# A change to a kernel

A Trainium2 kernel in raw Bass. Each change is traced through the code before it is run; then its result is given, and at the end why.

## The inputs

From the reference program:

~~~python
kernel_name = 'mk_recurrent_d1_jaxref_r8_281d79'
~~~

The reference program's inputs, by name, type and shape:

~~~text
L0_attn_x: float32 [16, 256, 128]
L0_attn_Wq: float32 [128, 128]
L0_attn_Aq: float32 [128, 8]
L0_attn_Bq: float32 [8, 128]
L0_attn_Wk: float32 [128, 128]
L0_attn_Ak: float32 [128, 8]
L0_attn_Bk: float32 [8, 128]
L0_attn_Wv: float32 [128, 128]
L0_attn_Av: float32 [128, 8]
L0_attn_Bv: float32 [8, 128]
L0_attn_Wp: float32 [128, 128]
L0_ffn_W1: float32 [8, 128, 512]
L0_ffn_b1: float32 [8, 512]
L0_ffn_W2: float32 [8, 512, 128]
L0_ffn_b2: float32 [8, 128]
L0_ffn_Wr: float32 [128, 8]
L0_ffn_br: float32 [8]
~~~

## The kernel

This version passes the check below. Parts that the changes do not touch are left out, as marked.

~~~python
from contextlib import ExitStack
import numpy as np
import concourse.bass as bass
import concourse.mybir as mybir
F32 = mybir.dt.float32
BF16 = mybir.dt.bfloat16
I32 = mybir.dt.int32
U32 = mybir.dt.uint32
ALU = mybir.AluOpType
ACT = mybir.ActivationFunctionType
AX = mybir.AxisListType
P = 128
NB, T, D = 16, 256, 128
NT = NB * T // P
H, DH = 16, 8
NP = H // 2
BLK = 64
NBLK = T // BLK
RANK = 8
LORA_SCALE = 16 / RANK
E, HID = 8, 512
VL = BLK + E
NC_H = HID // P
WE = HID + NC_H * D + NC_H
WB = WE + 2 * NC_H
SLOT_TILES = (NB * T + E * (P - 1)) // P
EPS = 1e-5
LN_GROUPS = (slice(0, NT // 4), slice(NT // 4, NT // 2), slice(NT // 2, NT))
NEG = -1e30
PLACES_Q = (slice(0, 3), slice(3, 6, 2), slice(4, 5))
PLACES_K = (slice(2, 5), slice(0, 6, 5), slice(1, 2))
TERMS = 6
CONST_ROW = 48
MAX_ROW = 54
LOADS = 4
UNITS = ([(3, (p, p + 1)) for p in range(0, NP, 2)] + [(2, (p, p + 1)) for p in range(0, NP, 2)]
         + [(1, tuple(range(p, p + 4))) for p in (0, 4)] + [(0, tuple(range(NP)))])
NU = len(UNITS)
PV_AFTER = {1: (0, 1), 3: (2, 3), 5: (4, 5), 7: (6, 7), 8: (8,), 9: (9,), 10: (10,)}
NPV = len(PV_AFTER)
BESIDE = NB - 6
EARLY_UNITS = {b: [(m // NU, m % NU) for m in range(2 * NU * n // (NB - BESIDE), 2 * NU * (n + 1) // (NB - BESIDE))]
               for n, b in enumerate(range(BESIDE, NB))}
CHOSEN = NB - 4
XT_GROUPS = [(0, 3)] + [(t, t + 4) for t in range(3, SLOT_TILES, 4)]
XS_LOADS = ((0, 1), (1, 3), (3, len(XT_GROUPS)))
TURNS = SLOT_TILES // 3
EXPERTS_AFTER, GATE_STEP, GATE_TILES = 4, 5, 2
GATE_CHUNKS = {GATE_STEP + c: (GATE_TILES * c, GATE_TILES * (c + 1)) for c in range(8)} | {13: (16, 20), 14: (20, 28), 15: (28, 32)}
GATHERED = {i: min(4 * (i - EXPERTS_AFTER + 1), NT) for i in range(EXPERTS_AFTER, NB)}
GATE_PIECES = (7, 8, 9, 10)
GATE_STEPS = list(GATE_CHUNKS)
GATE_OF = {n: c for c, (n0, n1) in enumerate(GATE_CHUNKS.values()) for n in range(n0, n1)}
RESIDUAL_STEP = [max(b + 2, GATE_STEPS[GATE_OF[2 * b + 1]]) for b in range(NB)]
def program(nc, x, w_dense, lora, br, w_experts, const_f32, const_bf16, q_const_rows, k_const_rows, out):
    x_tiles = x.rearrange("b (j p) d -> p (b j) d", p=P)
    out_tiles = out.rearrange("b (j p) d -> p (b j) d", p=P)
    qk_dram = nc.dram_tensor("qk_parts", [NB, 2, TERMS, P, T], BF16).ap()
    xs_dram = nc.dram_tensor("sorted_rows", [SLOT_TILES * P, D], F32).ap()
    y_dram = nc.dram_tensor("expert_rows", [SLOT_TILES * P, D], F32).ap()
    const_bf16, q_const_rows, k_const_rows = (a.bitcast(BF16) for a in (const_bf16, q_const_rows, k_const_rows))
    ctx = ExitStack()
    with ctx:
        def sb(name, shape, dt=F32):
            return ctx.enter_context(nc.sbuf_tensor(name, shape, dt))
        def sem(name):
            return ctx.enter_context(nc.semaphore(name))
        bank = [ctx.enter_context(nc.psum_tensor(f"bank{i}", [P, 512], F32)) for i in range(8)]
        cf = sb("cf", [P, 2 * P + 64])
        ident_f = cf[:, 0:P]
        ones_f = cf[:, P:2 * P]
        iota8 = cf[:, 2 * P:2 * P + 8]
        iota_tile = cf[0:1, 2 * P + 8:2 * P + 8 + SLOT_TILES]
        of_half = cf[:, 2 * P + 50:2 * P + 52]
        cb = sb("cb", [P, 2 * BLK + 3 * P], BF16)
        mask_qk = cb[:, 0:BLK]
        mask_kq = cb[:, BLK:2 * BLK]
        ident_b = cb[:, 2 * BLK:2 * BLK + P]
        before_b = cb[:, 2 * BLK + P:2 * BLK + 2 * P]
        ones_b = cb[:, 2 * BLK + 2 * P:2 * BLK + 3 * P]
        dense = sb("dense", [P, 4 * P + E])
        w_raw = dense[:, 0:3 * P].rearrange("p (n d) -> p n d", n=3)
        wp_sb = dense[:, 3 * P:4 * P]
        wr_sb = dense[:, 4 * P:4 * P + E]
        w_eff = sb("w_eff", [P, 2, P])
        w_v = sb("w_v", [P, 2, BLK + E])
        w_v_flat = w_v[:, :, :].rearrange("p a x -> p (a x)")
        lora_sb = sb("lora_sb", [RANK, 7 * P])
        lora_a, lora_b = (lora_sb[:, 3 * n * P:3 * (n + 1) * P].rearrange("p (n d) -> p n d", n=3) for n in range(2))
        b2_sb = lora_sb[:, 6 * P:7 * P]
        br_sb = sb("br_sb", [P, E])
        zeros = sb("zeros", [P, D])
        x_all = sb("x_all", [P, NT, D])
        xn_all = sb("xn_all", [P, NT, D])
        v_all = sb("v_all", [P, NB, NBLK, NP, DH])
        s_all = v_all[:, :, :, :, :].rearrange("p b n h d -> p (b n h d)").rearrange("p (t d) -> p t d", d=D)
        stats = sb("stats", [P, NT, 6])
        ln = sb("ln", [P, 8, NT])
        rstd, nmr = sb("rstd", [P, NT]), sb("nmr", [P, NT])
        xn_slot = sb("xn_slot", [P, 2, 2, D])
        xnT_slot = sb("xnT_slot", [P, 2, T])
        w_slots = sb("w_slots", [P, 3, WB])
        w_slot = [w_slots[:, r] for r in range(3)]
        slots_flat = w_slots[:, :, :].rearrange("p r f -> p (r f)")
# ... lines 105 to 140 left out
        names = """weights_in x_in0 x_in1 x_in2 x_in3 zero_src zeros_out lora_ps w_eff_done experts_in
            crelu c_mm c_row_done c_bc_ps c_bc_done stats_done var_done std_done dve_seq ln_done
            xn_done xn_kept xT_ps xT_done qk_ps lg_ps part1_done rem_done part2_done part3_done v_done lg_done
            qk1_out0 qk1_out1 qk2_out0 qk2_out1 qk3_out0 qk3_out1 const_rows_in diag_zero vd_zero vd_one onehot_done rank_ps slots_done tile_expert_done scattered
            qd_ks_in0 qd_ks_in1 qs_kd_in0 qs_kd_in1 max_in0 max_in1 s_ps max_done mT_ps nmax1 nmax_r nmax2 nmax3 nmaxT_done
# ... lines 146 to 148 left out
        S = {n: sem(n) for n in names}
        def wait(eng, name, value):
            if not isinstance(value, int) or value > 0:
                eng.wait_ge(S[name], value)
        def lens(unit):
            n, pairs = UNITS[unit]
            return n, pairs, BLK * (n + 1)
        def attention_steps(body, eng, experts=None):
            body(0, 0, False)
            with eng.Fori(0, EXPERTS_AFTER // 2) as k:
                body(k * 2 + 1, 1, False)
                body(k * 2 + 2, 0, False)
            if experts:
                experts()
            with eng.Fori(EXPERTS_AFTER // 2, 6) as k:
                body(k * 2 + 1, 1, True)
                body(k * 2 + 2, 0, True)
            for i in (13, 14, 15):
                body(i, i % 2, i in GATE_CHUNKS)
        def has(i, low, high):
            return not isinstance(i, int) or low <= i <= high
        def projection_steps(turn, project, eng, statistics=None, beside=None):
            turn(0, 0, True)
            turn(1, 1, True)
            for b in range(4):
                project(b, b % 2, b < 2)
                if b < 3:
                    turn(b + 2, b % 2, False)
                if statistics and b in (0, 3):
                    statistics(1 + b // 3)
            with eng.Fori(2, BESIDE // 2) as k:
                turn(k * 2 + 1, 1, False)
                project(k * 2, 0, False)
                turn(k * 2 + 2, 0, False)
                project(k * 2 + 1, 1, False)
            for b in range(BESIDE, NB):
                if b + 1 < NB:
                    turn(b + 1, (b + 1) % 2, False)
                project(b, b % 2, False)
                if beside:
                    for n, u in EARLY_UNITS[b]:
                        beside(n, u)
        block = ctx.enter_context(nc.Block())
        @block.sync
        def _(sp):
            for c in range(4):
                tiles = slice(c * NT // 4, (c + 1) * NT // 4)
                sp.dma_start(x_all[:, tiles, :], x_tiles[:, tiles, :]).then_inc(S[f"x_in{c}"], 16)
                if c == 1:
                    for dst, src in ((dense[:, :], w_dense), (lora_sb[:, :], lora), (cf[:, :], const_f32),
                                     (br_sb[:, :], br.partition_broadcast(P)), (cb[:, :], const_bf16)):
                        sp.dma_start(dst, src).then_inc(S["weights_in"], 16)
            stacks = ((q_plain_all, q_diag_all, q_const_rows), (k_plain_all, k_diag_all, k_const_rows))
            const_rows = [slice(64 * a + CONST_ROW, 64 * a + 64) for a in range(2)]
            for plain, diag, src in stacks:
                for a, rows in enumerate(const_rows):
                    sp.dma_start(plain[rows].rearrange("x r p t -> x (r p t)"), src[a]).then_inc(S["const_rows_in"], 16)
            def diag_const_rows():
                sp.wait_ge(S["diag_zero"], 2)
                for plain, diag, src in stacks:
                    for a, rows in enumerate(const_rows):
                        sp.dma_start(diag[rows, :, :, a].rearrange("x r p t -> x (r p) t"),
                                     src[a].rearrange("x (n t) -> x n t", t=T)).then_inc(S["const_rows_in"], 16)
            def store_parts(b, r):
                for part in range(2):
                    sp.wait_ge(S[f"part{part + 1}_done"], b + 1)
                    for s, places in enumerate((PLACES_Q, PLACES_K)):
                        dst = qk_dram[bass.ds(b, 1), s, places[part]].rearrange("o c p t -> p (o c) t")
                        copies = len(range(*places[part].indices(TERMS)))
                        sp.dma_start(dst, parts[:, r, part, s].unsqueeze(1).to_broadcast([P, copies, T])).then_inc(S[f"qk{part + 1}_out{r}"], 16)
            def load_stack(dst, diag, is_q, b, name):
                for a in range(2):
                    src = qk_dram[bass.ds(b, 1), 0 if is_q else 1, :, 64 * a:64 * a + 64].rearrange("o c x t -> (o c) x t")
                    rows = slice(64 * a, 64 * a + CONST_ROW)
                    if diag:
                        sp.dma_start(dst[rows, :, a], src).then_inc(S[name], 16)
                    else:
                        sp.dma_start(dst[rows].rearrange("r p t -> r (p t)"),
                                     src.rearrange("c (d p) t -> c d (p t)", p=NP)).then_inc(S[name], 16)
            def load_for_max(b, r):
                load_stack(q_diag[r], True, True, b, f"qd_ks_in{r}")
                load_stack(k_plain[r], False, False, b, f"qd_ks_in{r}")
            def load_for_probs(b, r):
                load_stack(q_plain[r], False, True, b, f"qs_kd_in{r}")
                load_stack(k_diag[r], True, False, b, f"qs_kd_in{r}")
            def load_max_rows(b, r):
                sp.wait_ge(S["nmaxT_done"], b + 1)
                for a in range(2):
                    rows = slice(64 * a + MAX_ROW, 64 * a + MAX_ROW + 3)
                    sp.dma_start(q_plain[r][rows], nmaxT[r][:, a * T:(a + 1) * T]).then_inc(S[f"max_in{r}"], 16)
            def store_batches(k0, k1):
                with sp.Fori(k0, k1) as k:
                    for r in range(2):
                        store_parts(k * 2 + r, r)
            store_batches(0, 2)
            diag_const_rows()
            store_batches(2, 3)
            sp.wait_ge(S["const_rows_in"], 16 * 8)
            for r in range(2):
                sp.wait_ge(S[f"qk3_out{r}"], 16)
                sp.wait_ge(S[f"qk1_out{r}"], 32)
                sp.wait_ge(S[f"qk2_out{r}"], 32)
            load_for_max(0, 0)
            store_batches(3, 5)
            load_for_max(1, 1)
            store_batches(5, 7)
            load_for_probs(0, 0)
            store_parts(NB - 2, 0)
            load_max_rows(0, 0)
            sp.wait_ge(S["qk3_out0"], 32)
            sp.wait_ge(S["qk1_out0"], 64)
            sp.wait_ge(S["qk2_out0"], 64)
            load_for_max(2, 0)
            store_parts(NB - 1, 1)
            for r in range(2):
                sp.wait_ge(S[f"qk3_out{r}"], 16 * NB // 2)
                sp.wait_ge(S[f"qk1_out{r}"], 32 * NB // 2)
                sp.wait_ge(S[f"qk2_out{r}"], 32 * NB // 2)
            def load_expert(e):
                sp.dma_start(w_all[:, bass.ds(e, 1), 0:WE].rearrange("p o f -> p (o f)"),
                             w_experts[bass.ds(e, 1)].rearrange("o p f -> (o p) f")).then_inc(S["experts_in"], 16)
            def store_out(b0, b1):
                sp.wait_ge(S["res_done"], b1)
                tiles = slice(2 * b0, 2 * b1)
                sp.dma_start(out_tiles[:, tiles, :], s_all[:, tiles, :]).then_inc(S["stored"], 16)
            def step(i, r, gate):
                if has(i, 0, 14):
                    wait(sp, "st_ps", i * NU)
                    load_for_probs(i + 1, 1 - r)
                if has(i, 0, 12):
                    sp.wait_ge(S["s_ps"], (i + 2) * NU)
                    load_for_max(i + 3, 1 - r)
                if has(i, 0, 14):
                    load_max_rows(i + 1, 1 - r)
                if isinstance(i, int) and i == 0:
                    sp.wait_ge(S["zero_src"], 1)
                    sp.dma_start(xs_dram.rearrange("(p r) d -> p r d", p=P),
                                 zeros[:, :].unsqueeze(1).to_broadcast([P, SLOT_TILES, D])).then_inc(S["zeros_out"], 16)
                if not isinstance(i, int) and not gate:
                    for n in range(2):
                        load_expert(i * 2 + n - 2)
                if isinstance(i, int) and i >= 13:
                    store_out(*{13: (0, 8), 14: (8, 10), 15: (10, 13)}[i])
            def experts():
                sp.wait_ge(S["scattered"], 16 * NT)
                rows = xs_dram.rearrange("(t p) d -> p t d", p=P)
                for c, (g0, g1) in enumerate(XS_LOADS):
                    if c == 1:
                        sp.wait_ge(S["pv_ps"], (EXPERTS_AFTER + 1) * NPV)
                    t0, t1 = XT_GROUPS[g0][0], XT_GROUPS[g1 - 1][1]
                    dst = y_slot[:, :, :] if c == 0 else xs_all[:, t0:t1, :]
                    sp.dma_start(dst, rows[:, t0:t1, :]).then_inc(S[f"xs_in{c}"], 16)
                def store_y(t, r):
                    sp.wait_ge(S["y_done"], t + 1)
                    sp.dma_start(y_dram[bass.ds(t * P, P), :], y_slot[:, r, :]).then_inc(S[f"y_out{r}"], 16)
                with sp.Fori(0, TURNS) as k:
                    for r in range(3):
                        store_y(k * 3 + r, r)
            attention_steps(step, sp, experts)
            for b in (13, 14, 15):
                store_out(b, b + 1)
            sp.wait_ge(S["stored"], 6 * 16)
        @block.gpsimd
        def _(pool):
            pool.memset(zeros[:, :], 0.0).then_inc(S["zero_src"], 1)
            for diag in (q_diag_all, k_diag_all):
                pool.memset(diag[:, :, :, :, :], 0.0).then_inc(S["diag_zero"], 1)
            for r in range(2):
                pool.memset(v_diag[r][:, :, :, :], 0.0).then_inc(S["vd_zero"], 1)
            pool.wait_ge(S["vd_zero"], 2)
            pool.wait_ge(S["weights_in"], 16 * 5)
# ... lines 320 to 322 left out
            def third_part(b, r, first):
                if not first:
                    pool.wait_ge(S[f"qk3_out{r}"], (b - r) * 8)
                pool.wait_ge(S["part2_done"], b + 1)
                pool.tensor_tensor(parts[:, r, 2], rem[:, r].rearrange("p (s t) -> p s t", s=2), parts[:, r, 1], ALU.subtract).then_inc(S["part3_done"], 1)
                pool.wait_ge(S["part3_done"], b + 1)
                pool.wait_ge(S["vd_one"], 2)
                both = qk_dram[bass.ds(b, 1)].rearrange("o s c p t -> p (o s c) t")
                first, second = PLACES_Q[2].start, TERMS + PLACES_K[2].start
                pool.dma_start(both[:, first:second + 1:second - first], parts[:, r, 2]).then_inc(S[f"qk3_out{r}"], 16)
            def spread_v(b, r):
                v = v_all[:, bass.ds(b, 1)].rearrange("p o n h d -> p (o n h) d")
                pool.tensor_tensor(v_halves[r][:, :, :, 0:DH], v.unsqueeze(2).to_broadcast([P, NBLK * NP, 2, DH]),
                                   of_half.unsqueeze(1).unsqueeze(3).to_broadcast([P, NBLK * NP, 2, DH]),
                                   ALU.mult).then_inc(S["vdiag_done"], 1)
            def beside(n, u):
                if u == NU // 2:
                    spread_v(n, n)
            projection_steps(lambda b, r, first: None, third_part, pool, None, beside)
            def scatter(tiles):
                for n in tiles:
                    pool.indirect_dma_start(xs_dram[:, :], bass.IndirectOffsetOnAxis(slot_of[:, n:n + 1], axis=0),
                                            xn_all[:, n, :], None).then_inc(S["scattered"], 16)
            def gather(tiles):
                for n in tiles:
                    pool.indirect_dma_start(y_tok[:, n, :], None, y_dram[:, :],
                                            bass.IndirectOffsetOnAxis(slot_of[:, n:n + 1], axis=0)).then_inc(S["gathered"], 16)
            def pre_gate(c):
                n0, n1 = GATE_CHUNKS[GATE_STEPS[c]]
                pool.tensor_tensor(y_tok[:, n0:n1, :], y_tok[:, n0:n1, :],
                                   c_bc[:, :].unsqueeze(1).to_broadcast([P, n1 - n0, D]), ALU.add).then_inc(S["fz"], 1)
            def gate_product(c):
                n0, n1 = GATE_CHUNKS[GATE_STEPS[c]]
                pool.wait_ge(S["fr"], len(GATE_PIECES) * (c + 1))
                pool.tensor_tensor(y_tok[:, n0:n1, :], y_tok[:, n0:n1, :],
                                   gate_e[GATE_STEPS[c] % 2][:, 0:(n1 - n0) * D].rearrange("p (j d) -> p j d", d=D), ALU.mult).then_inc(S["fg"], 1)
            def residual(b):
                tiles = slice(2 * b, 2 * b + 2)
                pool.wait_ge(S["s_done"], b + 1)
                pool.wait_ge(S["fg"], GATE_OF[2 * b + 1] + 1)
                pool.tensor_tensor(s_all[:, tiles, :], s_all[:, tiles, :], y_tok[:, tiles, :], ALU.mult).then_inc(S["fs"], 1)
                pool.wait_ge(S["fs"], b + 1)
                pool.tensor_tensor(s_all[:, tiles, :], s_all[:, tiles, :], x_all[:, tiles, :], ALU.add).then_inc(S["res_done"], 1)
            for i in range(NB):
                for b in {0: (), EXPERTS_AFTER: (i + 1, i + 2), EXPERTS_AFTER + 1: ()}.get(i, (i + 1,)):
                    if b < NB:
                        wait(pool, "pv_ps", (b - 1) * NPV)
                        spread_v(b, b % 2)
                if i == 0:
                    pool.wait_ge(S["slots_done"], 1)
                    pool.wait_ge(S["zeros_out"], 16)
                    pool.wait_ge(S["xn_kept"], NB)
                if i < EXPERTS_AFTER:
                    scatter(range(i * NT // EXPERTS_AFTER, (i + 1) * NT // EXPERTS_AFTER))
                if i == EXPERTS_AFTER:
                    pool.wait_ge(S["c_bc_done"], 1)
                    for r in range(3):
                        pool.wait_ge(S[f"y_out{r}"], 16 * TURNS)
                    gather(range(GATE_TILES))
                if i + 1 in GATE_CHUNKS:
                    pool.wait_ge(S["gathered"], 16 * GATHERED.get(i - 1, GATE_TILES))
                    pre_gate(GATE_STEPS.index(i + 1))
                if i >= EXPERTS_AFTER:
                    gather(range(GATHERED.get(i - 1, GATE_TILES), GATHERED[i]))
                if i in GATE_CHUNKS:
                    gate_product(GATE_STEPS.index(i))
                for b in range(NB):
                    if RESIDUAL_STEP[b] == i:
                        residual(b)
            for b in range(NB):
                if RESIDUAL_STEP[b] >= NB:
                    residual(b)
        @block.scalar
        def _(act):
            def deviation(group):
                g = LN_GROUPS[group]
                act.wait_ge(S["var_done"], group + 1)
                act.activation(ln[:, 4, g], ln[:, 3, g], ACT.Sqrt).then_inc(S["std_done"], 1)
            deviation(0)
            def turn_x(b, r, first):
                act.wait_ge(S["xT_ps"], b + 1)
                if not first:
                    act.wait_ge(S["lg_ps"], b - 1)
                act.activation(xnT_slot[:, r, :], bank[r][:, 0:T], ACT.Copy).then_inc(S["xT_done"], 1)
                act.wait_ge(S["xn_done"], 2 * b + 2)
                act.activation(xn_all[:, bass.ds(b * 2, 2), :], xn_slot[:, r], ACT.Copy).then_inc(S["xn_kept"], 1)
            def evacuate(b, r, first):
                act.wait_ge(S["qk_ps"], b + 1)
                if not first:
                    act.wait_ge(S[f"qk1_out{r}"], (b - r) * 16)
                act.activation(parts[:, r, 0], bank[2 + r][:, :].rearrange("p (s t) -> p s t", s=2), ACT.Copy).then_inc(S["part1_done"], 1)
                act.wait_ge(S["lg_ps"], b + 1)
                act.activation(v_all[:, bass.ds(b, 1)].rearrange("p o n h d -> p (o n) (h d)"),
                               bank[4 + r][:, 0:NBLK * VL].rearrange("p (n x) -> p n x", x=VL)[:, :, 0:BLK], ACT.Copy).then_inc(S["v_done"], 1)
                act.wait_ge(S["rem_done"], b + 1)
                if not first:
                    act.wait_ge(S[f"qk2_out{r}"], (b - r) * 16)
                act.activation(parts[:, r, 1], rem[:, r].rearrange("p (s t) -> p s t", s=2), ACT.Copy).then_inc(S["part2_done"], 1)
            def max_rows(b, r):
                act.wait_ge(S["mT_ps"], b + 1)
                if has(b, 2, 15):
                    act.wait_ge(S[f"max_in{r}"], (b - r) * 16)
                act.activation(nmaxT[r][:, :], bank[5][0:3 * NP, :], ACT.Copy).then_inc(S["nmaxT_done"], 1)
            def early(n, u):
                if (n, u) == (1, 2):
                    max_rows(0, 0)
            projection_steps(turn_x, evacuate, act, deviation, early)
            def out_o2T(b):
                act.wait_ge(S["o2T_ps"], b + 1)
                act.activation(o2T[:, :], bank[7][:, 0:2 * P], ACT.Copy).then_inc(S["o2T_done"], 1)
            def out_s(b):
                act.wait_ge(S["s_out_ps"], b + 1)
                act.activation(s_all[:, bass.ds(b * 2, 2), :], bank[7][:, 2 * P:4 * P].rearrange("p (j d) -> p j d", d=D),
                               ACT.Copy).then_inc(S["s_done"], 1)
            def gate_exp(i, r):
                if isinstance(i, int):
                    (n0, n1), c = GATE_CHUNKS[i], GATE_STEPS.index(i)
                    tiles, width = slice(n0, n1), n1 - n0
                else:
                    c = i - GATE_STEP
                    tiles, width = bass.ds(c * GATE_TILES, GATE_TILES), GATE_TILES
                act.wait_ge(S["fz"], c + 1)
                act.wait_ge(S["y_done"], SLOT_TILES)
                act.activation(gate_e[r][:, 0:width * D].rearrange("p (j d) -> p j d", d=D), y_tok[:, tiles, :],
                               ACT.Exp, scale=-1.0).then_inc(S["fe"], 1)
            def step(i, r, gate):
                for u in range(NU):
                    n, pairs, ln_u = lens(u)
                    w = ln_u * len(pairs)
                    act.wait_ge(S["st_ps"], i * NU + u + 1)
                    wait(act, "pv_ps", i * NPV)
                    act.activation(probs[:, u, 0:w], bank[2 + (u + r) % 2][:, 0:w], ACT.Exp).then_inc(S["exp_done"], 1)
                    if has(i, 0, 14) and u == 4:
                        max_rows(i + 1, 1 - r)
                    if has(i, 1, 15):
                        if u == 7:
                            out_o2T(i - 1)
                        if u == 9:
                            out_s(i - 1)
                    if gate and u == 5:
                        gate_exp(i, r)
                act.wait_ge(S["pv_ps"], (i + 1) * NPV)
                wait(act, "otok_ps", i)
                act.activation(oT[:, :], bank[4][:, :], ACT.Copy).then_inc(S["oT_done"], 1)
            def experts():
                act.wait_ge(S["experts_in"], 16 * E)
                act.activation(rb1[:, :, :], w_all[:, :, HID + NC_H * D:WE], ACT.Relu).then_inc(S["crelu"], 1)
                act.wait_ge(S["tile_expert_done"], 1)
                act.wait_ge(S["bias_done"], 2)
                def turn_xs(g):
                    t0, t1 = XT_GROUPS[g]
                    act.wait_ge(S["xsT_ps"], g + 1)
                    act.activation(xs_all[:, t0:t1, :], bank[6 + g % 2][:, 0:(t1 - t0) * P].rearrange("p (t d) -> p t d", d=D),
                                   ACT.Copy).then_inc(S["xsT_done"], 1)
                def copy_weights(t, r):
                    e = act.value_load(tile_expert[0:1, bass.ds(t, 1)], min_val=0, max_val=E - 1)
                    wait(act, "y_ps", t - 2)
                    act.activation(w_slot[r], w_all[:, bass.ds(e, 1), :].rearrange("p o f -> p (o f)"), ACT.Copy).then_inc(S["w_done"], 1)
                copy_weights(0, 0)
                turn_xs(0)
                turn_xs(1)
                copy_weights(1, 1)
                act.wait_ge(S["c_mm"], 1)
                act.activation(c_row[:, :], bank[5][0:1, 0:D], ACT.Copy).then_inc(S["c_row_done"], 1)
                for g in range(2, len(XT_GROUPS)):
                    turn_xs(g)
                    if g == 2:
                        act.wait_ge(S["c_bc_ps"], 1)
# ... lines 491 to 499 left out
        def _(dve):
            seq = [0]
            def then(ins):
                seq[0] += 1
                ins.then_inc(S["dve_seq"], 1)
                dve.wait_ge(S["dve_seq"], seq[0])
            def moments(c):
                dve.wait_ge(S[f"x_in{c}"], 16)
                for n in range(c * NT // 4, (c + 1) * NT // 4):
                    last = dve.bn_stats(stats[:, n, :], x_all[:, n, :])
                then(last)
# ... lines 511 to 537 left out
            def normalise(b, r, first):
                if not first:
                    dve.wait_ge(S["xT_ps"], b - 1)
                    dve.wait_ge(S["xn_kept"], b - 1)
                for j in range(2):
                    tile = bass.ds(b * 2 + j, 1)
                    dve.tensor_scalar(xn_slot[:, r, j, :], x_all[:, tile, :].rearrange("p o d -> p (o d)"),
                                      rstd[:, tile], nmr[:, tile], ALU.mult, ALU.add).then_inc(S["xn_done"], 1)
            def remainder(b, r, first):
                dve.wait_ge(S["part1_done"], b + 1)
                if not first:
                    dve.wait_ge(S["part3_done"], b - 1)
                dve.tensor_tensor(rem[:, r].rearrange("p (s t) -> p s t", s=2), bank[2 + r][:, :].rearrange("p (s t) -> p s t", s=2),
                                  parts[:, r, 0], ALU.subtract).then_inc(S["rem_done"], 1)
                dve.wait_ge(S["v_done"], b + 1)
                dve.tensor_tensor(logits[:, bass.ds(b * 2, 2), :], bank[4 + r][:, 0:NBLK * VL].rearrange("p (j x) -> p j x", x=2 * VL)[:, :, BLK:VL],
                                  br_sb[:, :].unsqueeze(1).to_broadcast([P, 2, E]), ALU.add).then_inc(S["lg_done"], 1)
            def unit_max(b, r, u, first_bank=0):
                n, pairs, ln_u = lens(u)
                dve.wait_ge(S["s_ps"], b * NU + u + 1)
                dve.tensor_reduce(row_max[r][:, n, pairs[0]:pairs[-1] + 1],
                                  bank[first_bank + (u + r) % 2][:, 0:ln_u * len(pairs)].rearrange("p (c k) -> p c k", k=ln_u),
                                  AX.X, ALU.max).then_inc(S["max_done"], 1)
            def max_parts(b, r):
                dve.wait_ge(S["max_done"], (b + 1) * NU)
                if has(b, 2, 15):
                    dve.wait_ge(S["mT_ps"], b - 1)
                dve.tensor_scalar(nmax[r][:, :, 0, :], row_max[r][:, :, :], -1.0, None, ALU.mult).then_inc(S["nmax1"], 1)
                dve.wait_ge(S["nmax1"], b + 1)
                dve.scalar_tensor_tensor(nmax_rem[:, :, :], row_max[r][:, :, :], -1.0, nmax[r][:, :, 0, :],
                                         ALU.mult, ALU.subtract).then_inc(S["nmax_r"], 1)
                dve.wait_ge(S["nmax_r"], b + 1)
                dve.tensor_copy(nmax[r][:, :, 1, :], nmax_rem[:, :, :]).then_inc(S["nmax2"], 1)
                dve.wait_ge(S["nmax2"], b + 1)
                dve.tensor_tensor(nmax[r][:, :, 2, :], nmax_rem[:, :, :], nmax[r][:, :, 1, :], ALU.subtract).then_inc(S["nmax3"], 1)
            shape = [P, NT, E]
            m3 = [rt[:, c, :].rearrange("p (n e) -> p n e", e=E) for c in range(6)]
            def choose(b0, b1):
                n = slice(2 * b0, 2 * b1)
                some = [P, 2 * (b1 - b0), E]
                iota3 = iota8.unsqueeze(1).to_broadcast(some)
                dve.wait_ge(S["lg_done"], b1)
                then(dve.tensor_reduce(r32[:, 0, n], logits[:, n, :], AX.X, ALU.max))
                then(dve.tensor_tensor(m3[0][:, n, :], logits[:, n, :], r32[:, 0, n].unsqueeze(2).to_broadcast(some), ALU.is_equal))
                then(dve.tensor_tensor(m3[0][:, n, :], m3[0][:, n, :], iota3, ALU.mult))
                then(dve.tensor_reduce(r32[:, 1, n], m3[0][:, n, :], AX.X, ALU.min))
                dve.tensor_tensor(onehot_b[:, n, :], iota3, r32[:, 1, n].unsqueeze(2).to_broadcast(some), ALU.is_equal).then_inc(S["onehot_done"], 1)
# ... lines 585 to 587 left out
            for b in range(4):
# ... lines 589 to 592 left out
                if b in (1, 2):
                    moments(b + 1)
            with dve.Fori(2, BESIDE // 2) as k:
                for r in range(2):
                    normalise(k * 2 + 2 + r, r, False)
                    remainder(k * 2 + r, r, False)
            for b in range(BESIDE, NB):
                if b + 2 < NB:
                    normalise(b + 2, b % 2, False)
                remainder(b, b % 2, False)
                if b == CHOSEN:
                    choose(0, CHOSEN)
                for n, u in EARLY_UNITS[b]:
                    unit_max(n, n, u, 6)
                    if u == NU - 1:
                        max_parts(n, n)
            choose(CHOSEN, NB)
            def running_counts():
                dve.wait_ge(S["rank_ps"], 2)
                dve.memset(r32[:, 2, :], 0.0)
                then(dve.tensor_copy(m3[1], bank[7][:, NT * E:2 * NT * E].rearrange("p (n e) -> p n e", e=E)))
                for e in range(E):
                    last = dve.tensor_tensor_scan(m3[2][:, :, e], m3[1][:, :, e], r32[:, 2, :], 0.0, ALU.add, ALU.add)
                then(last)
            def segments():
                then(dve.tensor_scalar(r8[:, 0, :], m3[2][:, NT - 1, :], float(P - 1), None, ALU.add))
                then(dve.tensor_copy(r8i[:, 0, :], r8[:, 0, :]))
                then(dve.tensor_scalar(r8i[:, 1, :], r8i[:, 0, :], P.bit_length() - 1, None, ALU.arith_shift_right))
                then(dve.tensor_copy(r8[:, 1, :], r8i[:, 1, :]))
                then(dve.tensor_tensor_scan(r8[:, 2, :], r8[:, 1, :], r32[:, 2, 0:E], 0.0, ALU.add, ALU.add))
                then(dve.tensor_tensor(r8[:, 3, :], r8[:, 2, :], r8[:, 1, :], ALU.subtract))
                then(dve.tensor_scalar(r8[:, 4, :], r8[:, 3, :], float(P), None, ALU.mult))
            def token_slots():
                then(dve.tensor_tensor(m3[3], m3[2], m3[1], ALU.subtract))
                then(dve.tensor_tensor(m3[4], bank[7][:, 0:NT * E].rearrange("p (n e) -> p n e", e=E), m3[3], ALU.add))
                then(dve.tensor_tensor(m3[5], m3[4], r8[:, 4, :].unsqueeze(1).to_broadcast(shape), ALU.add))
                then(dve.tensor_tensor(m3[4], m3[5], onehot_b[:, :, :], ALU.mult))
                then(dve.tensor_reduce(r32[:, 3, :], m3[4], AX.X, ALU.add))
                dve.tensor_copy(slot_of[:, :], r32[:, 3, :]).then_inc(S["slots_done"], 1)
            def tile_experts():
                te_shape = [1, SLOT_TILES, E]
                then(dve.tensor_tensor(te_cmp[:, :, :], iota_tile.unsqueeze(2).to_broadcast(te_shape),
                                       r8[0:1, 2, :].unsqueeze(1).to_broadcast(te_shape), ALU.is_ge))
                then(dve.tensor_reduce(te_f[:, 0, :], te_cmp[:, :, :], AX.X, ALU.add))
                then(dve.tensor_scalar(te_f[:, 1, :], te_f[:, 0, :], float(E - 1), None, ALU.min))
                dve.tensor_copy(tile_expert[:, :], te_f[:, 1, :]).then_inc(S["tile_expert_done"], 1)
            def divide(b):
                dve.wait_ge(S["otok_ps"], b + 1)
                ov = bank[6][:, :].rearrange("p (c k) -> p c k", k=16)
                wait(dve, "o2T_ps", b)
                dve.reciprocal(rz[:, :], ov[:, :, DH]).then_inc(S["rz_done"], 1)
                dve.wait_ge(S["rz_done"], b + 1)
                dve.tensor_tensor(o_tok[:, :, :].rearrange("p j (c d) -> p (j c) d", d=DH), ov[:, :, 0:DH],
                                  rz[:, :].unsqueeze(2).to_broadcast([P, 2 * H, DH]), ALU.mult).then_inc(S["otok_done"], 1)
            def gate_recip(i, r, u):
                c, n = (GATE_STEPS.index(i), GATE_CHUNKS[i][1] - GATE_CHUNKS[i][0]) if isinstance(i, int) else (i - GATE_STEP, GATE_TILES)
                e = gate_e[r][:, 0:n * D]
                if u == 6:
                    dve.wait_ge(S["fe"], c + 1)
                    dve.tensor_scalar(e, e, 1.0, None, ALU.add).then_inc(S["fd"], 1)
                    dve.wait_ge(S["fd"], c + 1)
                if u in GATE_PIECES:
                    w, q = n * D // len(GATE_PIECES), GATE_PIECES.index(u)
                    piece = e[:, q * w:(q + 1) * w]
                    dve.reciprocal(piece, piece).then_inc(S["fr"], 1)
            ROUTING = {3: running_counts, 5: segments, 7: token_slots, 9: tile_experts}
            def step(i, r, gate):
                for u in range(NU):
                    if has(i, 0, 13):
                        unit_max(i + 2, r, u)
                    if u == 3 and has(i, 1, 15):
                        divide(i - 1)
                    if gate:
                        gate_recip(i, r, u)
                    if isinstance(i, int) and i == 0 and u in ROUTING:
                        ROUTING[u]()
                if has(i, 0, 13):
                    max_parts(i + 2, r)
            def relu(t, r):
                dve.wait_ge(S["h_ps"], t + 1)
                wait(dve, "y_ps", t - 2)
                for c in range(NC_H):
                    last = dve.tensor_scalar(hT[:, r, c, :], bank[r][:, c * P:(c + 1) * P], w_slot[r][:, WE + c:WE + c + 1],
                                             w_slot[r][:, WE + NC_H + c:WE + NC_H + c + 1], ALU.max, ALU.add)
                last.then_inc(S["h_done"], 1)
            def keep_y(t, r, turn):
                dve.wait_ge(S["y_ps"], t + 1)
                if turn is not None:
                    dve.wait_ge(S[f"y_out{r}"], turn * 16)
                dve.tensor_copy(y_slot[:, r, :], bank[3 + r][:, 0:D]).then_inc(S["y_done"], 1)
            def experts():
                dve.wait_ge(S["experts_in"], 16 * E)
                b1 = w_all[:, :, HID + NC_H * D:WE]
                dve.tensor_scalar(w_all[:, :, WE:WE + NC_H], b1, -1.0, None, ALU.mult).then_inc(S["bias_done"], 1)
                dve.tensor_scalar(w_all[:, :, WE + NC_H:WB], b1, 0.0, None, ALU.min).then_inc(S["bias_done"], 1)
                relu(0, 0)
                for t in (1, 2):
                    relu(t, t)
                    keep_y(t - 1, t - 1, None)
                relu(3, 0)
                keep_y(2, 2, None)
                for t in (4, 5):
                    relu(t, t - 3)
                    keep_y(t - 1, t - 4, 1)
                with dve.Fori(2, TURNS) as k:
                    relu(k * 3, 0)
                    keep_y(k * 3 - 1, 2, k - 1)
                    for r in (1, 2):
                        relu(k * 3 + r, r)
                        keep_y(k * 3 + r - 1, r - 1, k)
                keep_y(SLOT_TILES - 1, 2, TURNS - 1)
            attention_steps(step, dve, experts)
            divide(NB - 1)
        @block.tensor
        def _(pe):
            pe.wait_ge(S["zero_src"], 1)
            cold = zeros[:, :].bitcast(BF16)
            for n in range(16):
                pe.matmul(bank[7][:, :], cold[:, 0:P], cold.unsqueeze(1).to_broadcast([P, 2, 2 * D]), start=True, stop=True)
            pe.wait_ge(S["weights_in"], 16 * 5)
            for n in range(3):
                last = pe.matmul(bank[0][:, n * P:(n + 1) * P], lora_b[:, n, :], lora_a[:, n, :], start=(n == 0), stop=True,
                                 skip_group_check=True)
            last.then_inc(S["lora_ps"], 1)
            pe.wait_ge(S["w_eff_done"], 1)
            def turn(b, r, first):
                pe.wait_ge(S["xn_done"], 2 * b + 2)
                if not first:
                    pe.wait_ge(S["xT_done"], b - 1)
                for j in range(2):
                    last = pe.transpose(bank[r][:, j * P:(j + 1) * P], xn_slot[:, r, j, :], ident_f)
                last.then_inc(S["xT_ps"], 1)
            def project(b, r, first):
                pe.wait_ge(S["xT_done"], b + 1)
                if not first:
                    pe.wait_ge(S["rem_done"], b - 1)
                by_block = xnT_slot[:, r, :].rearrange("p (k i) -> p i k", k=NBLK)
                for n in range(2):
                    last = pe.matmul(bank[2 + r][:, n * T:(n + 1) * T], w_eff[:, n, :], by_block, start=(n == 0),
                                     stop=True, skip_group_check=True)
                last.then_inc(S["qk_ps"], 1)
                if not first:
                    pe.wait_ge(S["v_done"], b - 1)
                    pe.wait_ge(S["lg_done"], b - 1)
                if isinstance(b, int) and b == NB - 1:
                    pe.wait_ge(S["nmaxT_done"], 1)
                for n in range(NBLK):
                    for a in range(2):
                        w0, w1 = ((0, BLK + E), (BLK, 2 * BLK + E))[a] if a == n % 2 else ((0, BLK), (BLK + E, 2 * BLK + E))[a]
                        c0 = n * VL + w0 - a * (BLK + E)
                        last = pe.matmul(bank[4 + r][64 * a:64 * a + 64, c0:c0 + w1 - w0], xnT_slot[:, r, n * BLK:(n + 1) * BLK],
                                         w_v_flat[:, w0:w1], start=(n == 0), stop=True, skip_group_check=True)
                last.then_inc(S["lg_ps"], 1)
            def count():
                pe.wait_ge(S["onehot_done"], 2)
                oh = onehot_b[:, :, :].rearrange("p n e -> p (n e)")
                pe.matmul(bank[7][:, 0:NT * E], before_b, oh, start=True, stop=True, skip_group_check=True).then_inc(S["rank_ps"], 1)
                pe.matmul(bank[7][:, NT * E:2 * NT * E], ones_b, oh, start=True, stop=True, skip_group_check=True).then_inc(S["rank_ps"], 1)
            def blocks(columns, low, high):
                return columns.rearrange("p (i k) -> p i k", k=NBLK)[:, :, low:high]
            def max_scores(b, r, u, first_bank=0):
                n, pairs, ln_u = lens(u)
                if u == 0:
                    pe.wait_ge(S[f"qd_ks_in{r}"], (b - r) * (LOADS * 8) + LOADS * 16)
                wait(pe, "max_done", b * NU + u - 1)
                ps = bank[first_bank + (u + r) % 2]
                for c, p in enumerate(pairs):
                    pe.matmul(ps[:, c * ln_u:(c + 1) * ln_u], q_diag[r][:, p].rearrange("x h t -> x (h t)")[:, n::NBLK], blocks(k_plain[r][:, p, :], 0, n + 1),
                              start=(c == 0), stop=False, skip_group_check=True)
                pe.matmul(ps[:, 0:ln_u * len(pairs)].rearrange("p (c k) -> p c k", k=ln_u)[:, :, n::n + 1], ident_b,
                          mask_qk.unsqueeze(1).to_broadcast([P, len(pairs), BLK]), start=False, stop=True,
                          skip_group_check=True).then_inc(S["s_ps"], 1)
            def scores(b, r, u):
                n, pairs, ln_u = lens(u)
                kb = NBLK - 1 - n
                if u == 0:
                    pe.wait_ge(S[f"qs_kd_in{r}"], (b - r) * (LOADS * 8) + LOADS * 16)
                    pe.wait_ge(S[f"max_in{r}"], (b - r) * 16 + 32)
                wait(pe, "exp_done", b * NU + u - 1)
                ps = bank[2 + (u + r) % 2]
                for c, p in enumerate(pairs):
                    pe.matmul(ps[:, c * ln_u:(c + 1) * ln_u], k_diag[r][:, p].rearrange("x h t -> x (h t)")[:, kb::NBLK], blocks(q_plain[r][:, p, :], kb, NBLK),
                              start=(c == 0), stop=False, skip_group_check=True)
                pe.matmul(ps[:, 0:ln_u * len(pairs)].rearrange("p (c k) -> p c k", k=ln_u)[:, :, 0::n + 1], ident_b,
                          mask_kq.unsqueeze(1).to_broadcast([P, len(pairs), BLK]), start=False, stop=True,
                          skip_group_check=True).then_inc(S["st_ps"], 1)
            def values(b, r, u):
                if u == 1:
                    pe.wait_ge(S["vdiag_done"], b + 1)
                    wait(pe, "oT_done", b)
                pe.wait_ge(S["exp_done"], b * NU + u + 1)
                for w in PV_AFTER[u]:
                    n, pairs, ln_u = lens(w)
                    kb = NBLK - 1 - n
                    for c, p in enumerate(pairs):
                        j, g = p % 4, p // 4
                        by_block = bank[4][32 * j:32 * j + 32, g * T:(g + 1) * T].rearrange("p (k i) -> p i k", k=NBLK)
                        last = pe.matmul(by_block[:, :, kb:NBLK], v_diag[r][:, kb, p, :],
                                         probs[:, w, c * ln_u:(c + 1) * ln_u], start=(kb == 0 and g == 0), stop=(kb == NBLK - 1),
                                         skip_group_check=True)
                last.then_inc(S["pv_ps"], 1)
            def turn_max(b, r):
                pe.wait_ge(S["nmax3"], b + 1)
                wait(pe, "nmaxT_done", b)
                for n in range(NBLK):
                    last = pe.matmul(bank[5][0:3 * NP, n::NBLK], nmax[r][:, n].rearrange("p c h -> p (c h)"), ident_b, start=(n == 0),
                                     stop=True, skip_group_check=True)
                last.then_inc(S["mT_ps"], 1)
            def turn_o(b):
                pe.wait_ge(S["oT_done"], b + 1)
                wait(pe, "otok_done", b)
                for j in range(2):
                    for g in range(2):
                        last = pe.transpose(bank[6][:, (j * 2 + g) * P:(j * 2 + g + 1) * P], oT[:, g * T + j * P:g * T + (j + 1) * P], ident_f)
                last.then_inc(S["otok_ps"], 1)
            def turn_o_back(b):
                pe.wait_ge(S["otok_done"], b + 1)
                wait(pe, "s_done", b)
                for j in range(2):
                    last = pe.transpose(bank[7][:, j * P:(j + 1) * P], o_tok[:, j, :], ident_f)
                last.then_inc(S["o2T_ps"], 1)
            def out_project(b):
                pe.wait_ge(S["o2T_done"], b + 1)
                for j in range(2):
                    last = pe.matmul(bank[7][:, (2 + j) * P:(3 + j) * P], o2T[:, j * P:(j + 1) * P], wp_sb[:, :],
                                     start=True, stop=True, skip_group_check=True)
                last.then_inc(S["s_out_ps"], 1)
            def early(n, u):
                max_scores(n, n, u, 6)
                if (n, u) == (1, 1):
                    pe.wait_ge(S["v_done"], NB - 2)
                    pe.wait_ge(S["lg_done"], NB - 2)
                    turn_max(0, 0)
            projection_steps(turn, project, pe, None, early)
            pe.wait_ge(S["xT_done"], NB)
            pe.wait_ge(S["rem_done"], NB)
            pe.wait_ge(S["v_done"], NB)
            pe.wait_ge(S["lg_done"], NB)
            def step(i, r, gate):
                for u in range(NU):
                    scores(i, r, u)
                    if has(i, 0, 13):
                        max_scores(i + 2, r, u)
                    if u - 1 in PV_AFTER:
                        values(i, r, u - 1)
                    if has(i, 0, 14) and u == 3:
                        turn_max(i + 1, 1 - r)
                    if isinstance(i, int) and i == 0 and u == 2:
                        count()
                    if has(i, 1, 15):
                        if u == 1:
                            turn_o(i - 1)
                        if u == 6:
                            turn_o_back(i - 1)
                        if u == 8:
                            out_project(i - 1)
                values(i, r, NU - 1)
            def experts():
                b = EXPERTS_AFTER
                pe.wait_ge(S["max_done"], (b + 3) * NU)
                pe.wait_ge(S["exp_done"], (b + 1) * NU)
                pe.wait_ge(S["oT_done"], b + 1)
                pe.wait_ge(S["nmaxT_done"], b + 2)
                pe.wait_ge(S["s_done"], b)
                def add_row():
                    pe.wait_ge(S["crelu"], 1)
                    for e in range(E):
                        for c in range(NC_H):
                            pe.matmul(bank[5][0:1, 0:D], rb1[:, e, c:c + 1], w_all[:, e, HID + c * D:HID + (c + 1) * D],
                                      start=(e == 0 and c == 0), stop=False)
                    pe.matmul(bank[5][0:1, 0:D], ones_f[0:E, 0:1], b2_sb, start=False, stop=True).then_inc(S["c_mm"], 1)
                def spread_row():
                    pe.wait_ge(S["c_row_done"], 1)
                    pe.matmul(bank[5][:, D:2 * D], ones_f[0:1, :], c_row[:, :], start=True, stop=True).then_inc(S["c_bc_ps"], 1)
                def turn_xs(g):
                    t0, t1 = XT_GROUPS[g]
                    pe.wait_ge(S[f"xs_in{[g0 <= g < g1 for g0, g1 in XS_LOADS].index(True)}"], 16)
                    wait(pe, "xsT_done", g - 1)
                    for t in range(t0, t1):
                        rows = y_slot[:, t, :] if g == 0 else xs_all[:, t, :]
                        last = pe.transpose(bank[6 + g % 2][:, (t - t0) * P:(t - t0 + 1) * P], rows, ident_f)
                    last.then_inc(S["xsT_ps"], 1)
                def hidden(t, r):
                    pe.wait_ge(S["xsT_done"], 1 if isinstance(t, int) else len(XT_GROUPS))
                    pe.wait_ge(S["w_done"], t + 1)
                    wait(pe, "h_done", t - 2)
                    for c in range(NC_H):
                        last = pe.matmul(bank[r][:, c * P:(c + 1) * P], w_slot[r][:, c * P:(c + 1) * P],
                                         xs_all[:, bass.ds(t, 1), :].rearrange("p o d -> p (o d)"), start=(c == 0),
                                         stop=True, skip_group_check=True)
                    last.then_inc(S["h_ps"], 1)
                def output(t, r):
                    pe.wait_ge(S["h_done"], t + 1)
                    wait(pe, "y_done", t - 2)
                    for c in range(NC_H):
                        last = pe.matmul(bank[3 + r][:, 0:D], hT[:, r, c, :], w_slot[r][:, HID + c * D:HID + (c + 1) * D],
                                         start=(c == 0), stop=(c == NC_H - 1))
                    last.then_inc(S["y_ps"], 1)
# ... lines 891 to 914 left out
    def bf16_bits(a):
        u = np.asarray(a, np.float32).view(np.uint32)
        return ((u + 0x7fff + ((u >> 16) & 1)) >> 16).astype(np.uint16)
    def value(bits):
        return (bits.astype(np.uint32) << 16).view(np.float32)
# ... lines 920 to 933 left out
    cut, rest = [], rise
# ... lines 935 to 944 left out
def kernel(L0_attn_x, L0_attn_Wq, L0_attn_Aq, L0_attn_Bq, L0_attn_Wk, L0_attn_Ak, L0_attn_Bk, L0_attn_Wv, L0_attn_Av,
# ... lines 946 to 948 left out
    def pair_order(w):
        w = np.asarray(w)
        return w.reshape(w.shape[0], NP, 2, DH).transpose(0, 2, 3, 1).reshape(w.shape[0], H * DH)
    def halves(w):
        w = np.asarray(w)
        return w.reshape(w.shape[0], NP, 2, DH).transpose(0, 2, 1, 3).reshape(w.shape[0], H * DH)
# ... lines 955 to 966 left out
    }
    arrays = {n: np.ascontiguousarray(a) for n, a in arrays.items()}
    nc = bacc.Bacc("TRN2", target_bir_lowering=False, num_devices=1)
    args = [nc.dram_tensor(n, a.shape, mybir.dt.from_np(a.dtype), kind="ExternalInput").ap() for n, a in arrays.items()]
    out = nc.dram_tensor("out", (NB, T, D), F32, kind="ExternalOutput").ap()
# ... lines 972 to 975 left out
~~~

## The check

Each version is built for the chip and then run in the instruction-level simulator with its race detector on. The run must end, and the outputs must be finite and agree with the reference within bounds. A version can fail by a data race, a semaphore race, a deadlock, NaN or inf, wrong values, a read of memory that it has not written, or a refusal by the build. The simulator fills memory that was never written with NaN and refuses most reads of bytes that still belong to an earlier tile. The race detector takes semaphore waits and drains, with what follows from them, as order. Queue order serves between TensorE's matmuls and transposes, except in the row-tile case below; on another engine it does not order a compute instruction's write after an earlier compute instruction's read, whatever the distance. It also counts as data races, when nothing orders them, two engines on one PSUM bank and 32-partition quadrant, reads included; two matmuls from different row tiles of one tiling mode into one bank and quadrant; and two Pool instructions in which different Q7 cores both read or both write the same 16 partitions, the cores being counted from each operand's start partition. A wait on an engine's compute instruction covers its earlier compute instructions. Most reads of SBUF or PSUM bytes last written under another tensor's name are refused, padding included.

## Change 1, to the kernel above

~~~diff
--- before.py
+++ after.py
@@ -38,7 +38,7 @@
 NU = len(UNITS)
 PV_AFTER = {1: (0, 1), 3: (2, 3), 5: (4, 5), 7: (6, 7), 8: (8,), 9: (9,), 10: (10,)}
 NPV = len(PV_AFTER)
-BESIDE = NB - 6
+BESIDE = NB - 8
 EARLY_UNITS = {b: [(m // NU, m % NU) for m in range(2 * NU * n // (NB - BESIDE), 2 * NU * (n + 1) // (NB - BESIDE))]
                for n, b in enumerate(range(BESIDE, NB))}
 CHOSEN = NB - 4
@@ -240,19 +240,20 @@
                 with sp.Fori(k0, k1) as k:
                     for r in range(2):
                         store_parts(k * 2 + r, r)
-            store_batches(0, 2)
+            store_batches(0, 1)
             diag_const_rows()
-            store_batches(2, 3)
+            store_batches(1, 2)
             sp.wait_ge(S["const_rows_in"], 16 * 8)
             for r in range(2):
                 sp.wait_ge(S[f"qk3_out{r}"], 16)
                 sp.wait_ge(S[f"qk1_out{r}"], 32)
                 sp.wait_ge(S[f"qk2_out{r}"], 32)
             load_for_max(0, 0)
-            store_batches(3, 5)
+            store_batches(2, 4)
             load_for_max(1, 1)
-            store_batches(5, 7)
+            store_batches(4, 6)
             load_for_probs(0, 0)
+            store_batches(6, 7)
             store_parts(NB - 2, 0)
             load_max_rows(0, 0)
             sp.wait_ge(S["qk3_out0"], 32)
@@ -715,6 +716,7 @@
                                  skip_group_check=True)
             last.then_inc(S["lora_ps"], 1)
             pe.wait_ge(S["w_eff_done"], 1)
+            last_odd = (next(b for b, units in EARLY_UNITS.items() if (1, 1) in units) - 1) // 2 * 2 + 1
             def turn(b, r, first):
                 pe.wait_ge(S["xn_done"], 2 * b + 2)
                 if not first:
@@ -734,7 +736,7 @@
                 if not first:
                     pe.wait_ge(S["v_done"], b - 1)
                     pe.wait_ge(S["lg_done"], b - 1)
-                if isinstance(b, int) and b == NB - 1:
+                if isinstance(b, int) and b == last_odd + 2:
                     pe.wait_ge(S["nmaxT_done"], 1)
                 for n in range(NBLK):
                     for a in range(2):
@@ -820,8 +822,8 @@
             def early(n, u):
                 max_scores(n, n, u, 6)
                 if (n, u) == (1, 1):
-                    pe.wait_ge(S["v_done"], NB - 2)
-                    pe.wait_ge(S["lg_done"], NB - 2)
+                    pe.wait_ge(S["v_done"], last_odd + 1)
+                    pe.wait_ge(S["lg_done"], last_odd + 1)
                     turn_max(0, 0)
             projection_steps(turn, project, pe, None, early)
             pe.wait_ge(S["xT_done"], NB)
~~~

### Trace

1. Hunks in diff order.
- `BESIDE = NB - 8`: from 10 to 8. It alters `EARLY_UNITS` and the Fori bounds in `projection_steps` and in the Vector engine's own copy. Banks 6 and 7 are touched by the early units.
- `store_batches` ranges on sync: `diag_const_rows` and the three early loads move relative to the stores (`qk*_out`, `const_rows_in`, `qd_ks_in`).
- `last_odd` in the TensorE block: a new Python constant from `EARLY_UNITS`.
- `project`: the `nmaxT_done` guard moves from `b == NB - 1` to `b == last_odd + 2` (bank 5).
- `early` on TensorE: the waits on `v_done` and `lg_done` move from 14 to `last_odd + 1` (bank 5).

2. `EARLY_UNITS` by hand. `UNITS` has 4 + 4 + 2 + 1 entries, so NU = 11 and there are 22 early units. With NB - BESIDE = 8, the range for n runs from 22n//8 to 22(n+1)//8, giving bounds 0, 2, 5, 8, 11, 13, 16, 19, 22.
- b=8: m 0,1; b=9: 2-4; b=10: 5-7; b=11: 8-10; b=12: 11,12; b=13: 13-15; b=14: 16-18; b=15: 19-21.
- As (m//11, m%11): b=12 holds (1,0),(1,1), and b=13 holds (1,2),(1,3),(1,4).
- Old version, 6 batches: bounds 0, 3, 7, 11, 14, 18, 22, so b=13 held m 11-13, that is (1,0),(1,1),(1,2) together.

3. Loop coverage. `with eng.Fori(2, BESIDE // 2)` is now k = 2, 3: turns 5 to 8 and projects 4 to 7; the tail begins with turn(9), project(8). The Vector Fori normalises 6 to 9 and does remainders 4 to 7; its tail begins with normalise(10), remainder(8). No batch is missed or repeated.

4. Sync order. Are the early loads of batch 0 and 1 parts still behind their stores? Batches 0 and 1 are stored by `store_batches(0, 1)`, 2 and 3 by `store_batches(1, 2)`. Then `qk1_out{r}` >= 32, `qk2_out{r}` >= 32 and `qk3_out{r}` >= 16 are awaited. Could batch 2's increments on `qk1_out0` fill the 32? `evacuate(2, 0)` waits `qk1_out0` >= (2-0)*16 = 32 before raising `part1_done` to 3, and the store of batch 2 waits for that. The same gate holds for `qk2_out`, and `third_part(2)` waits `qk3_out0` >= 16. So the counts are unambiguous.

5. `diag_const_rows` earlier: it waits `diag_zero` >= 2, raised by Pool's opening memsets, which have only `zero_src` in front of them. Nothing there needs a later store. The ranges 0-1, 1-2, 2-4, 4-6, 6-7 plus `store_parts(NB - 2, 0)` and `store_parts(NB - 1, 1)` cover 16 batches.

6. Early loads against TensorE consumption. At b=8, `max_scores(0, 0, 0, 6)` needs `qd_ks_in0` >= 64. `load_for_max(0, 0)` is issued after batch 3's store, so it needs no project beyond 3. At b=12, `max_scores(1, 1, 0, 6)` needs `qd_ks_in1` >= 64; `load_for_max(1, 1)` follows the store of batch 7. Both can be met.

7. `last_odd`. (1,1) is in b=12, so (12 - 1)//2*2 + 1 = 11. Under the old map it would be 13, giving 14 and 15, the old constants. So `early` now waits `v_done` >= 12 and `lg_done` >= 12, and `project` guards at b = 13. `turn_max(0, 0)` writes `bank[5][0:3 * NP, ...]`, and bank 5 is `bank[4 + r]` for odd batches. Its last earlier user is batch 11, read by `v_done` 12 and `lg_done` 12. The bank conflict suspected there does not arise. It also waits `nmax3` >= 1, from `max_parts(0, 0)` after unit (0,10), m = 10, at b=11 on the Vector engine; this is reachable.

8. Who raises `nmaxT_done` to 1, and when? Only ScalarE's `max_rows`, called first from its `early`: `if (n, u) == (1, 2): max_rows(0, 0)`. By step 2, (1,2) belongs to b=13. In `projection_steps`, the tail does `turn(b + 1, ...)`, then `project(b, ...)`, then `beside`. On ScalarE that means turn_x(14), evacuate(13), then `max_rows(0, 0)`.

9. Can evacuate(13) finish before `max_rows(0, 0)`? It waits `qk_ps` >= 14, copies part 1, then `act.wait_ge(S["lg_ps"], b + 1)`, that is `lg_ps` >= 14. On TensorE, project(13) raises `qk_ps` to 14, then waits `v_done` >= 12 and `lg_done` >= 12, and then, because 13 == last_odd + 2, `pe.wait_ge(S["nmaxT_done"], 1)`. Only after that come the value matmuls with `last.then_inc(S["lg_ps"], 1)`, the fourteenth increment.
- TensorE holds at `nmaxT_done` >= 1, count 0.
- ScalarE holds at `lg_ps` >= 14, count 13.
- The increment of `nmaxT_done` sits behind ScalarE's wait in its own stream.

10. Could another path break the cycle? `lg_ps` is incremented only in `project`, once per batch; there is no other printed `nmaxT_done` increment. The omitted lines lie in experts, kernel, shape constants and statistics; `statistics` runs on the Vector engine, for the last time after remainder(3), and `experts` runs after the attention has begun, both outside this window. In the old version the guard stood in project(15), while `max_rows(0, 0)` ran after evacuate(13), two batches ahead, so no cycle existed there.

11. Remaining places. The Vector engine's remainder(13) waits `v_done` >= 14 and stops too; Pool's third_part(13) waits `part2_done` >= 14; sync stops in `store_parts` for batch 13. Pool's `spread_v(0, 0)` moves to b=10, behind `part2_done` >= 11, which covers `v_all` of batch 0. No race is found before batch 13 among the changed accesses: banks 6 and 7 still alternate under `max_done`, and bank 5 is guarded by step 7.

12. Forecast: the first fault met is a circular wait at batch 13 between TensorE (`nmaxT_done` >= 1 in project) and ScalarE (`lg_ps` >= 14 in evacuate). It comes from (1,1) and (1,2) now falling in different batches, and it happens on every schedule. The run is expected to hang.

Verdict before the run: it deadlocks (chance of passing: 3 in 100).

### Result

The version deadlocked.

~~~text
DeadlockException: Deadlock detected!
simulate(): machine quiescent with 46 timeline(s) still parked — deadlock:
  core 0 I-1347: parked on SemWait { wait: SyncWait { sync_type: semaphore, id: 125, ant_name: Some("lg_ps"), wait_mode: sem_ge_imm, wait_value: Some(14), wait_reg: None }, receive_overhead_ns: 8 }
  core 0 I-2430: parked on SemWait { wait: SyncWait { sync_type: semaphore, id: 130, ant_name: Some("v_done"), wait_mode: sem_ge_imm, wait_value: Some(14), wait_reg: None }, receive_overhead_ns: 7 }
  core 0 I-256: parked on SemWait { wait: SyncWait { sync_type: semaphore, id: 128, ant_name: Some("part2_done"), wait_mode: sem_ge_imm, wait_value: Some(14), wait_reg: None }, receive_overhead_ns: 0 }
  core 0 I-3349: parked on SemWait { wait: SyncWait { sync_type: semaphore, id: 160, ant_name: Some("nmaxT_done"), wait_mode: sem_ge_imm, wait_value: Some(1), wait_reg: None }, receive_overhead_ns: 29 }
[cut]
~~~

## Trying a fix

Steps 8 to 10 found this fault. I-1347 is ScalarE's `lg_ps` >= 14 in evacuate(13), and I-3349 is TensorE's `nmaxT_done` >= 1 in project(13). The `v_done` and `part2_done` waits at 14 follow from it. `max_rows(0, 0)` has to precede evacuate(13), in the batch of `turn_max(0, 0)`. The message is cut.

~~~diff
--- before.py
+++ after.py
@@ -426,5 +426,5 @@
                 act.activation(nmaxT[r][:, :], bank[5][0:3 * NP, :], ACT.Copy).then_inc(S["nmaxT_done"], 1)
             def early(n, u):
-                if (n, u) == (1, 2):
+                if (n, u) == (1, 1):
                     max_rows(0, 0)
             projection_steps(turn_x, evacuate, act, deviation, early)
~~~

ScalarE now runs `max_rows(0, 0)` after evacuate(12). Its wait for `mT_ps` needs only project(12), units (1,0) and (1,1), and `nmax3` from batch 11, so the guard in project(13) can be met. The early bank 5 copy is ordered by `mT_ps` and `nmaxT_done`. The remaining risk is a second fault after batch 13 that the hang hid, such as storage shared in left-out lines by the earlier loads. A pass is likely. Chance of passing: 86 in 100.

The patched version passed the check.

The run confirms that the cycle is gone and that the earlier loads and early units bring no second fault in the simulator; the patched version was not run on a chip. The patch cures the fault and keeps every line of the change. It gives up one freedom: ScalarE now waits for `mT_ps` before turn_x(14) and evacuate(13). It is not the only mend that the printed lines allow: with `last_odd` and `turn_max(0, 0)` both taken from unit (1, 2), the guard would stand in project(15), and `max_rows(0, 0)` could stay after evacuate(13) (not run).

## Why change 1 failed

The rule comes from the code: an increment that stands behind a wait in one engine's stream cannot satisfy that wait, nor one that the wait depends on. Before the change the guard stood in `project(15)`, while (1, 1) and (1, 2) both lay in batch 13, so `max_rows(0, 0)` ran ahead of the guard's batch. A chip would hang too: the Trainium skill's page on debugging hangs names unsatisfiable semaphore waits as a cause (not run).

The trace in hindsight. The forecast was right. Step 9 decided it, on the split found in step 2. Step 10's list of where the omitted lines lie is too short: lines 320 to 322 stand in Pool's opening and lines 589 to 592 in the Vector engine's first four batches; the forecast does not rest on it. The bounds 0, 2, 5, 8, 11, 13, 16, 19, 22, `last_odd` 11 and the counts of 64 on `qd_ks_in` hold. Step 11's waits on `v_done` and `part2_done` at 14 appear in the message as well. Step 10 leaned on left-out lines for the absence of another `nmaxT_done` increment; the hang bears that out up to this point. The sync reordering and the earlier bank 5 write, closed in steps 4 to 7, are unchanged in the patched version, which passed.

To carry over. When a schedule table is redistributed and a guard is derived from one entry of it, check in which batch the instruction that raises the guarded semaphore now falls, and whether its stream first waits on the guarded batch.
